# A change to a kernel

A Trainium2 kernel in Tile for eight cores. Each change is traced through the code before it is run; then its result is given, and at the end why.

## The inputs

From the reference program:

~~~python
kernel_name = 'mk_early_fusion_d1_tok_img1024_r4_a06761'
~~~

The reference program's inputs, by name, type and shape, before any split over the cores:

~~~text
x: bfloat16 [16, 3, 96, 96]
txt: bfloat16 [16, 77, 256]
L0_tok_ln1_g: bfloat16 [768]
L0_tok_ln1_b: bfloat16 [768]
L0_tok_W_proj: bfloat16 [768, 256]
L0_tok_b_proj: bfloat16 [256]
L0_tok_ln2_g: bfloat16 [256]
L0_tok_ln2_b: bfloat16 [256]
L0_tok_cls_token: bfloat16 [1, 1, 256]
L0_tok_pos_emb: bfloat16 [1, 37, 256]
L0_attn_w_attn: bfloat16 [768, 256]
L0_attn_w_proj: bfloat16 [256, 256]
L0_ffn_gate_w: bfloat16 [256, 8]
L0_ffn_w1: bfloat16 [8, 256, 1024]
L0_ffn_b1: bfloat16 [8, 1024]
L0_ffn_w2: bfloat16 [8, 1024, 256]
L0_ffn_b2: bfloat16 [8, 256]
~~~

## The kernel

This version passes the check below.

~~~python
import numpy as np
import ml_dtypes
import concourse.bass as bass
from concourse import mybir
from concourse.replica_groups import get_cc_xor_peer_info
BF = mybir.dt.bfloat16
F32 = mybir.dt.float32
F16 = mybir.dt.float16
U32 = mybir.dt.uint32
I32 = mybir.dt.int32
AF = mybir.ActivationFunctionType
ALU = mybir.AluOpType
AX = mybir.AxisListType
RANKS = ("core_a", "core_b", "hbm")
T = 114
CAP = 64
ZR = 101
NEG = -1.0e30
GROUP = [list(range(8))]
def input_shard_spec():
    return {
        "x": (RANKS, None, None, None),
        "txt": (RANKS, None, None),
    }
def _consts():
    n = np.arange(128)
    ident = np.eye(128, dtype=np.float32)
    mask = np.where(n[None, :] > n[:, None], NEG, 0.0).astype(np.float32)
    tri = (n[:, None] < n[None, :]).astype(np.float32)
    hm = (n[:, None] // 16 == np.arange(8)[None, :]).astype(np.float32)
    base = np.tile(float(CAP) * np.arange(8, dtype=np.float32), (128, 1))
    return np.concatenate([-ident, mask, tri, hm, base], 1)
def _slots():
    q, e, p = np.meshgrid(np.arange(4), np.arange(8), np.arange(16), indexing="ij")
    return (e * CAP + q * 16 + p).reshape(-1).astype(np.float16)[None].repeat(128, 0)
def kernel(tc, ins, outs):
    nc = tc.nc
    E = mybir.EngineType
    with tc.manual_schedule(engines={E.PE, E.DVE, E.Activation, E.SP}):
        _kernel(tc, nc, ins, outs)
def _kernel(tc, nc, ins, outs):
    V, S, P, PE = nc.vector, nc.scalar, nc.gpsimd, nc.tensor
    E = mybir.EngineType
    out = outs[0]
    g = {k[3:] if k.startswith("L0_") else k: v for k, v in ins.items()}
    cmat = _consts()
    cdram = nc.inline_tensor(cmat.astype(ml_dtypes.bfloat16), "cmat")
    e8_dram = nc.inline_tensor(np.arange(8, dtype=np.uint32)[None].repeat(128, 0), "e8c")
    io_dram = nc.inline_tensor(_slots(), "slotc")
    with tc.sbuf_pool(name="sb", bufs=1) as sb, tc.psum_pool(name="ps", bufs=7) as ps, tc.psum_pool(name="pd", bufs=1) as pd:
        def bank(shape, dt=F32):
            return ps.tile(shape, dt, name="bank", tag="bank")
        def row(ap):
            return ap.rearrange("(a d) -> a d", a=1)
        zero = sb.tile([128, 512], BF, name="zero")
        V.memset(zero[:], 0.0)
        ones = sb.tile([128, 128], BF, name="ones")
        V.memset(ones[:], 1.0)
        dummy = pd.tile([128, 512], F32, name="dummy")
        def warm(n, dep=None):
            for _ in range(n):
                rhs = zero[:] if dep is None else dep
                PE.matmul(dummy[0:128, 0 : rhs.free_size()], lhsT=zero[0 : rhs.partition_size(), 0:128], rhs=rhs, start=True, stop=True)
        x36 = sb.tile([36, 16, 6, 16], BF, name="x36")
        xw = sb.tile([36, 6, 16, 16], BF, name="xw")
        wt = sb.tile([128, 2, 3, 256], BF, name="wt")
        gb = sb.tile([128, 2, 2, 3], BF, name="gb")
        ident = sb.tile([128, 128], BF, name="ident")
        P.memset(ident[:], 1.0)
        P.affine_select(out=ident[:], in_=ident[:], pattern=[[1, 128]], compare_op=ALU.is_equal, fill=0.0, base=0, channel_multiplier=-1)
        epsT = sb.tile([128, 1], F32, name="epsT")
        P.memset(epsT[:], 1e-5)
        xc = sb.tile([128, 2, 3, 2, 64], BF, name="xc")
        xsq = sb.tile([128, 2, 3, 2, 64], BF, name="xsq")
        P.memset(xc[:], 0.0)
        P.memset(xsq[:], 0.0)
        wg = sb.tile([128, 2, 3, 256], F16, name="wg")
        hb = sb.tile([T, 2, 256], BF, name="hb")
        pb = sb.tile([T, 256], BF, name="pb")
        P.memset(pb[:], 0.0)
        cst = sb.tile([128, cmat.shape[1]], BF, name="cst")
        bpr = sb.tile([1, 256], BF, name="bpr")
        g2 = sb.tile([ZR, 256], BF, name="g2")
        wa = sb.tile([128, 6, 256], BF, name="wa")
        wp = sb.tile([128, 2, 256], BF, name="wp")
        gw = sb.tile([128, 2, 8], BF, name="gw")
        iota = sb.tile([T, 512], F16, name="iota")
        e8 = sb.tile([T, 8], U32, name="e8")
        b1n = sb.tile([8, 128], BF, name="b1n")
        b2r = sb.tile([1, 256], BF, name="b2r")
        w1 = sb.tile([128, 2, 1024], BF, name="w1")
        w2 = sb.tile([128, 8, 256], BF, name="w2")
        e01 = sb.tile([1, 2], BF, name="e01")
        P.memset(e01[:, 0:1], 0.0)
        P.memset(e01[:, 1:2], 1.0)
        S.preload_act_table_set("natural_log_exp_and_others")
        nc.sync.dma_start(out=x36[:].rearrange("p i w j -> p (i w j)"), in_=g["x"].rearrange("b c (h i) v -> (b c h) (i v)", i=16))
        nc.scalar.dma_start(out=gb[:, 0], in_=g["tok_ln1_g"].rearrange("(a p c) -> p a c", a=2, c=3))
        nc.sync.dma_start(out=wt[:].rearrange("p a c e -> p a (c e)"), in_=g["tok_W_proj"].rearrange("(a p c) e -> p a (c e)", a=2, c=3))
        nc.sync.dma_start(out=gb[:, 1], in_=g["tok_ln1_b"].rearrange("(a p c) -> p a c", a=2, c=3))
        nc.sync.dma_start(out=bpr[:], in_=row(g["tok_b_proj"]))
        nc.sync.dma_start(out=wa[:], in_=g["attn_w_attn"].rearrange("(j p) c -> p j c", p=128))
        nc.sync.dma_start(out=hb[37:T], in_=g["txt"].rearrange("b t d -> t b d"))
        nc.sync.dma_start(out=hb[0:1], in_=g["tok_cls_token"][0].unsqueeze(1).to_broadcast([1, 2, 256]))
        nc.sync.dma_start(out=hb[1:37], in_=g["tok_ln2_b"].rearrange("(a b d) -> a b d", a=1, b=1).to_broadcast([36, 2, 256]))
        nc.sync.dma_start(out=pb[0:37], in_=g["tok_pos_emb"][0])
        nc.sync.dma_start(out=g2[:], in_=row(g["tok_ln2_g"]).to_broadcast([ZR, 256]))
        nc.sync.dma_start(out=cst[:], in_=cdram[:, :])
        nc.sync.dma_start(out=wp[:], in_=g["attn_w_proj"].rearrange("(j p) c -> p j c", p=128))
        nc.sync.dma_start(out=gw[:], in_=g["ffn_gate_w"].rearrange("(k p) e -> p k e", p=128))
        nc.sync.dma_start(out=iota[:], in_=io_dram[0:T, :])
        nc.sync.dma_start(out=e8[:], in_=e8_dram[0:T, :])
        ex = bass.ds(nc.sync.partition_id(), 1)
        nc.sync.dma_start(out=b1n[:], in_=g["ffn_b1"][ex].rearrange("a (j p) -> (a j) p", p=128))
        nc.sync.dma_start(out=b2r[:], in_=g["ffn_b2"][ex])
        nc.sync.dma_start(out=w1[:], in_=g["ffn_w1"][ex].rearrange("a (k p) f -> p (a k) f", p=128))
        nc.sync.dma_start(out=w2[:], in_=g["ffn_w2"][ex].rearrange("a (k p) f -> p (a k) f", p=128))
        nident = cst[:, 0:128]
        mask = cst[:, 128:256]
        tri = cst[:, 256:384]
        hm = cst[:, 384:392]
        base = cst[:, 392:400]
        warm(7)
        xv = x36[:].rearrange("p i w j -> p w i j")
        V.tensor_copy(xw[:, 0:3], xv[:, 0:3])
        S.copy(xw[:, 3:5], xv[:, 3:5])
        P.tensor_copy(xw[:, 5:6], xv[:, 5:6])
        gf = sb.tile([128, 6], F32, name="gf")
        V.tensor_copy(gf[:], gb[:, 0].rearrange("p a c -> p (a c)"))
        xt_ps = [bank([128, 3, 2, 6, 6]) for _ in range(2)]
        for ih in range(2):
            for w in range(6):
                PE.matmul(
                    xt_ps[ih][:, :, :, :, w].rearrange("p c b h -> p b c h"),
                    lhsT=xw[:, w, ih * 8 : ih * 8 + 8, :].rearrange("p i j -> p (i j)"),
                    rhs=ident[0:36, 0:36].rearrange("p (b c h) -> p b c h", b=2, c=3),
                    start=True,
                    stop=True,
                )
        warm(2)
        def scale_w(eng, j):
            ih, c = j // 3, j % 3
            if eng is S:
                S.mul(wg[:, ih, c, :], wt[:, ih, c, :], gf[:, j : j + 1])
            else:
                V.tensor_scalar(wg[:, ih, c, :], wt[:, ih, c, :], gf[:, j : j + 1], None, op0=ALU.mult)
        def xin(t, ih):
            return t[:, ih].rearrange("p c b n -> p (c b) n")[:, :, 1:37], xt_ps[ih][:].rearrange("p c b h w -> p (c b) (h w)")
        scale_w(V, 0)
        V.tensor_copy(*xin(xc, 0))
        S.activation(*xin(xsq, 1), AF.Square)
        V.tensor_copy(*xin(xc, 1))
        S.activation(*xin(xsq, 0), AF.Square)
        for j in (1, 2, 3):
            scale_w(V, j)
        for j in (4, 5):
            scale_w(S, j)
        def tok(t, j):
            return t[:, j // 3, j % 3].rearrange("p b n -> p (b n)")[:, 0:ZR]
        su_ps = bank([ZR, 2])
        for j in range(6):
            PE.matmul(su_ps[:, 0:1], lhsT=tok(xc, j), rhs=ones[:, 0:1], start=(j == 0), stop=(j == 5))
        for j in range(6):
            PE.matmul(su_ps[:, 1:2], lhsT=tok(xsq, j), rhs=ones[:, 0:1], start=(j == 0), stop=(j == 5))
        z_ps = bank([ZR, 256])
        for j in range(6):
            PE.matmul(z_ps[:], lhsT=tok(xc, j), rhs=wg[:, j // 3, j % 3, :], start=(j == 0), stop=False)
        waT = sb.tile([128, 2, 768], BF, name="waT")
        def wa_t(half, c):
            t_ps = bank([128, 3, 128], BF)
            for jj in range(3):
                PE.transpose(t_ps[:, jj, :], wa[:, half * 3 + jj, c * 128 : c * 128 + 128], ident[:])
            return lambda: S.copy(waT[:, c, half * 384 : half * 384 + 384], t_ps[:].rearrange("p a b -> p (a b)"))
        gv_ps = bank([2, 256])
        for j in range(6):
            PE.matmul(gv_ps[:], lhsT=gb[:, :, j // 3, j % 3], rhs=wt[:, j // 3, j % 3, :], start=(j == 0), stop=False)
        PE.matmul(gv_ps[:], lhsT=e01[:], rhs=bpr[:], start=False, stop=True)
        wa_e = []
        st = sb.tile([ZR, 8], F32, name="st")
        sr = sb.tile([ZR, 2], F16, name="sr")
        var, vr0, l1, is2, nh1, s2 = (st[:, i : i + 1] for i in range(6))
        V.tensor_copy(st[:, 6:8], su_ps[:])
        V.tensor_tensor(s2, st[:, 6:7], st[:, 6:7], op=ALU.mult)
        V.tensor_scalar(sr[:, 0:1], st[:, 6:7], -1.0 / 768, None, op0=ALU.mult)
        V.scalar_tensor_tensor(vr0, s2, -1.0 / 768, st[:, 7:8], op0=ALU.mult, op1=ALU.add)
        V.tensor_scalar(var, vr0, 0.0, None, op0=ALU.max)
        S.activation(l1, var, AF.Ln, bias=epsT[0:ZR], scale=1.0 / 768)
        S.activation(sr[:, 1:2], l1, AF.Exp, scale=0.5)
        S.activation(is2, l1, AF.Exp, scale=-1.0)
        V.tensor_scalar(nh1, l1, -0.5, None, op0=ALU.mult)
        gv = sb.tile([2, 256], F16, name="gv")
        S.copy(gv[:], gv_ps[:])
        id16 = sb.tile([128, 128], F16, name="id16")
        P.tensor_copy(id16[:], ident[:])
        r_ps = bank([2, ZR], F16)
        PE.transpose(r_ps[:], sr[:], id16[0:ZR, 0:ZR])
        srT = sb.tile([2, ZR], F16, name="srT")
        V.tensor_copy(srT[:], r_ps[:])
        wa_e.append(wa_t(0, 0))
        wa_e.append(wa_t(0, 1))
        PE.matmul(z_ps[:], lhsT=srT[:], rhs=gv[:], start=False, stop=True)
        wa_e[0]()
        wa_e.append(wa_t(1, 0))
        wa_e.append(wa_t(1, 1))
        h = sb.tile([T, 2, 256], F32, name="h")
        P.tensor_tensor(h[:], hb[:], pb[:].unsqueeze(1).to_broadcast([T, 2, 256]), op=ALU.add)
        P.memset(g2[0:1], 0.0)
        P.memset(g2[64:65], 0.0)
        bs = sb.tile([ZR, 6], F32, name="bs")
        mv = sb.tile([ZR, 4], F32, name="mv")
        V.bn_stats(bs[:], z_ps[:])
        V.bn_aggr(mv[:, 0:2], bs[:])
        S.activation(mv[:, 2:3], mv[:, 1:2], AF.Ln, bias=epsT[0:ZR], scale=is2)
        S.activation(mv[:, 3:4], mv[:, 2:3], AF.Exp, scale=-0.5, bias=nh1)
        wa_e[1]()
        wa_e[2]()
        zg = sb.tile([ZR, 256], F32, name="zg")
        V.scalar_tensor_tensor(zg[:], z_ps[:], mv[:, 0:1], g2[:], op0=ALU.subtract, op1=ALU.mult)
        wpT = sb.tile([128, 2, 264], F16, name="wpT")
        wp_ps = bank([128, 2, 2, 128], BF)
        for c in range(2):
            for jj in range(2):
                PE.transpose(wp_ps[:, c, jj, :], wp[:, jj, c * 128 : c * 128 + 128], ident[:])
        cm_ps = bank([128, 8])
        for k in range(2):
            PE.matmul(cm_ps[:], lhsT=ones[:], rhs=gw[:, k, :], start=(k == 0), stop=(k == 1))
        gwc = sb.tile([128, 2, 8], F32, name="gwc")
        gwb = sb.tile([128, 2, 8], F16, name="gwb")
        for k in range(2):
            V.scalar_tensor_tensor(gwc[:, k, :], cm_ps[:], -1.0 / 256, gw[:, k, :], op0=ALU.mult, op1=ALU.add)
        xn = sb.tile([T, 2, 256], F16, name="xn")
        xnT = sb.tile([128, 2, 2, T], F16, name="xnT")
        lst = [(sb.tile([T, 6], F32, name=f"lb{b}"), sb.tile([T, 4], F32, name=f"lm{b}")) for b in range(2)]
        def add_h(b):
            V.scalar_tensor_tensor(h[0:37, b, :], zg[64 * b : 64 * b + 37, :], mv[64 * b : 64 * b + 37, 3:4], h[0:37, b, :], op0=ALU.mult, op1=ALU.add)
        def stats(b):
            V.bn_stats(lst[b][0][:], h[:, b, :])
        def aggr(b):
            V.bn_aggr(lst[b][1][:, 0:2], lst[b][0][:])
        def rstd(mm, n):
            S.activation(mm[:, 2:3], mm[:, 1:2], AF.Ln, bias=epsT[0:n], scale=1.0)
            S.activation(mm[:, 3:4], mm[:, 2:3], AF.Exp, scale=-0.5)
        hmx = sb.tile([128, 8, T], F16, name="hmx")
        P.tensor_copy(hmx[:], hm.unsqueeze(2).to_broadcast([128, 8, T]))
        id32 = sb.tile([128, 128], F32, name="id32")
        P.tensor_copy(id32[:], ident[:])
        own = [sb.tile([T, 256], BF, name=f"own{b}") for b in range(2)]
        allf = [sb.tile([T, 7, 256], BF, name=f"allf{b}") for b in range(2)]
        for b in range(2):
            P.memset(allf[b][:], 0.0)
        qT = sb.tile([128, 2, 2, T], F16, name="qT")
        kT = sb.tile([128, 2, 2, T], F16, name="kT")
        kx = sb.tile([128, 2, 2, 8, T], F16, name="kx")
        va = sb.tile([T, 2, 16, 17], F16, name="va")
        P.memset(va[:, :, :, 16:17], 1.0)
        hl = sb.tile([T, 2, 8], F32, name="hl")
        hT = sb.tile([128, 2, 2, T], F32, name="hT")
        def normed(b):
            V.tensor_scalar(xn[:, b, :], h[:, b, :], lst[b][1][:, 0:1], lst[b][1][:, 3:4], op0=ALU.subtract, op1=ALU.mult)
            t_ps = bank([128, 2, 128], F16)
            for c in range(2):
                PE.transpose(t_ps[:, c, 0:T], xn[:, b, c * 128 : c * 128 + 128], id16[0:T, 0:T])
            if b == 0:
                return lambda: V.tensor_copy(xnT[:, :, b, :], t_ps[:, :, 0:T])
            return lambda: S.copy(xnT[:, :, b, :], t_ps[:, :, 0:T])
        def h_t(b):
            t_ps = bank([128, 2, 128])
            for c in range(2):
                PE.transpose(t_ps[:, c, 0:T], h[:, b, c * 128 : c * 128 + 128], id32[0:T, 0:T])
            return lambda: S.copy(hT[:, b], t_ps[:, :, 0:T])
        def h_logits(b):
            l_ps = bank([T, 8])
            for c in range(2):
                PE.matmul(l_ps[:], lhsT=hT[:, b, c, :], rhs=gwc[:, c, :], start=(c == 0), stop=(c == 1))
            V.tensor_copy(hl[:, b, :], l_ps[:])
        def keys(b):
            k_ps = bank([128, 2, T])
            for hc in range(2):
                for c in range(2):
                    PE.matmul(k_ps[:, hc, :], lhsT=waT[:, c, 256 + hc * 128 : 384 + hc * 128], rhs=xnT[:, c, b], start=(c == 0), stop=(c == 1))
            S.copy(kT[:, b], k_ps[:])
        def queries(b):
            q_ps = bank([128, 2, T])
            for hc in range(2):
                for c in range(2):
                    PE.matmul(q_ps[:, hc, :], lhsT=waT[:, c, hc * 128 : hc * 128 + 128], rhs=xnT[:, c, b], start=(c == 0), stop=(c == 1))
            S.mul(qT[:, b], q_ps[:], 0.25)
        def values(b):
            v_ps = bank([T, 256])
            for c in range(2):
                PE.matmul(v_ps[:], lhsT=xnT[:, c, b, :], rhs=waT[:, c, 512:768], start=(c == 0), stop=(c == 1))
            S.copy(va[:, b, :, 0:16], v_ps[:].rearrange("p (h d) -> p h d", h=16))
        def mk_kx(b, hc, eng=V):
            eng.tensor_tensor(kx[:, b, hc], kT[:, b, hc].unsqueeze(1).to_broadcast([128, 8, T]), hmx[:], op=ALU.mult)
        warm(4)
        add_h(0)
        stats(0)
        aggr(0)
        add_h(1)
        rstd(lst[0][1], T)
        hT_e = h_t(0)
        warm(2)
        stats(1)
        wa_e[3]()
        xn_e = normed(0)
        aggr(1)
        rstd(lst[1][1], T)
        V.tensor_copy(gwb[:], gwc[:])
        hT_e()
        xn_e()
        warm(1)
        keys(0)
        xn_e = normed(1)
        xn_e()
        queries(0)
        hT_e = h_t(1)
        mk_kx(0, 0)
        keys(1)
        queries(1)
        mk_kx(0, 1)
        hT_e()
        mx = sb.tile([T, 2, 4, 4], BF, name="mx")
        pT = sb.tile([T, 2, 16, T], F16, name="pT")
        pM = sb.tile([T, 2, 16, T], F16, name="pM")
        on = sb.tile([T, 2, 256], F16, name="on")
        rec = sb.tile([T, 2, 16], F32, name="rec")
        oT = sb.tile([128, 2, 2, T], F16, name="oT")
        h2 = sb.tile([T, 2, 256], F32, name="h2")
        lg = sb.tile([T, 2, 8], F32, name="lg")
        o_ps = [None, None]
        jk = sb.tile([T, 4, T], BF, name="jk")
        def pass1(u):
            b, qd = u // 4, u % 4
            hc, e0 = qd // 2, (qd % 2) * 4
            s_ps = bank([T, 4, T])
            if u < 3:
                PE.matmul(s_ps[:], lhsT=ident[0:T, 0:T], rhs=mask[0:T, 0:T].unsqueeze(1).to_broadcast([T, 4, T]), start=True, stop=False)
            PE.matmul(s_ps[:], lhsT=qT[:, b, hc, :], rhs=kx[:, b, hc, e0 : e0 + 4, :], start=(u >= 3), stop=True)
            if u < 3:
                V.tensor_reduce(mx[:, b, qd, :], s_ps[:], axis=AX.X, op=ALU.max)
            else:
                for e in range(4):
                    V.tensor_tensor_reduce(jk[:, e, :], s_ps[:, e, :], mask[0:T, 0:T], scale=1.0, scalar=NEG, op0=ALU.add, op1=ALU.max, accum_out=mx[:, b, qd, e : e + 1])
        def pass2(u, parts=1, between=None):
            b, qd = u // 4, u % 4
            hc, e0, n = qd // 2, (qd % 2) * 4, 4 // parts
            for p in range(parts):
                st_ps = bank([T, n, T])
                for e in range(p * n, p * n + n):
                    PE.matmul(st_ps[:, e - p * n, :], lhsT=kx[:, b, hc, e0 + e, :], rhs=qT[:, b, hc, :], start=True, stop=False)
                    PE.matmul(st_ps[:, e - p * n, :], lhsT=mx[:, b, qd, e : e + 1].to_broadcast([T, T]), rhs=nident[0:T, 0:T], start=False, stop=True)
                sl = slice(qd * 4 + p * n, qd * 4 + p * n + n)
                S.activation(pT[:, b, sl, :], st_ps[:], AF.Exp)
                if p == 0 and between:
                    between()
                P.affine_select(out=pM[:, b, sl, :], in_=pT[:, b, sl, :], pattern=[[0, n], [1, T]], compare_op=ALU.is_ge, fill=0.0, base=0, channel_multiplier=-1)
        def pv(u):
            b, qd = u // 4, u % 4
            if qd == 0:
                o_ps[b] = bank([T, 16, 17])
            for e in range(4):
                hh = qd * 4 + e
                PE.matmul(o_ps[b][:, hh, :], lhsT=pM[:, b, hh, :], rhs=va[:, b, hh, :], start=True, stop=True)
        def norm(b):
            V.reciprocal(rec[:, b, :], o_ps[b][:, :, 16])
            V.tensor_tensor(on[:, b, :].rearrange("p (h d) -> p h d", h=16), o_ps[b][:, :, 0:16], rec[:, b, :].unsqueeze(2).to_broadcast([T, 16, 16]), op=ALU.mult)
        def o_t(b):
            t_ps = bank([128, 2, 128], F16)
            for c in range(2):
                PE.transpose(t_ps[:, c, 0:T], on[:, b, c * 128 : c * 128 + 128], id16[0:T, 0:T])
            S.copy(oT[:, b], t_ps[:, :, 0:T])
        def proj(b):
            y_ps = bank([T, 264])
            for c in range(2):
                PE.matmul(y_ps[:], lhsT=oT[:, b, c, :], rhs=wpT[:, c, :], start=(c == 0), stop=(c == 1))
            return y_ps
        pass1(0)
        mk_kx(1, 1, P)
        values(0)
        pass1(1)
        wg_ps = bank([128, 2, 8])
        for c in range(2):
            for k in range(2):
                PE.matmul(wg_ps[:, c, :], lhsT=wp[:, k, c * 128 : c * 128 + 128], rhs=gwb[:, k, :], start=(k == 0), stop=(k == 1))
        pass1(2)
        mk_kx(1, 0)
        S.copy(wpT[:, :, 0:256], wp_ps[:].rearrange("p c a b -> p c (a b)"))
        V.tensor_copy(wpT[:, :, 256:264], wg_ps[:])
        pass2(0)
        pass1(3)
        values(1)
        pass2(1)
        pass1(4)
        pass2(2)
        pass1(5)
        pv(0)
        pass2(3)
        pass1(6)
        pv(1)
        pass2(4)
        pass1(7)
        pv(2)
        pass2(5)
        pv(3)
        norm(0)
        pass2(6)
        pass2(7, 2, lambda: o_t(0))
        pv(4)
        h_logits(0)
        y0 = proj(0)
        pv(5)
        pv(6)
        m8 = sb.tile([T, 2, 8], F32, name="m8")
        ix = sb.tile([T, 2, 8], U32, name="ix")
        oh = sb.tile([T, 2, 8], BF, name="oh")
        D = sb.tile([T, 2, 512], F16, name="D")
        Dr = sb.tile([T, 2, 512], F16, name="Dr")
        xn2 = sb.tile([T, 2, 256], F16, name="xn2")
        rk = sb.tile([T, 2], F32, name="rk")
        junk = sb.tile([T, 2, 8], F32, name="junk")
        pr = sb.tile([T, 2, 4], F32, name="pr")
        sm = [sb.tile([T, 4], F32, name=f"sm{b}") for b in range(2)]
        sbn = [sb.tile([T, 6], F32, name=f"sbn{b}") for b in range(2)]
        def route(b, y_ps):
            V.tensor_tensor(lg[:, b, :], y_ps[:, 256:264], hl[:, b, :], op=ALU.add)
            V.tensor_tensor(h2[:, b, :], y_ps[:, 0:256], h[:, b, :], op=ALU.add)
            V.max(m8[:, b, :], lg[:, b, :])
        def route2(b):
            V.bn_stats(sbn[b][:], h2[:, b, :])
            V.max_index(ix[:, b, :], m8[:, b, :], lg[:, b, :])
            V.bn_aggr(sm[b][:, 0:2], sbn[b][:])
            V.tensor_tensor(oh[:, b, :], e8[:], ix[:, b, 0:1].to_broadcast([T, 8]), op=ALU.is_equal)
            V.tensor_scalar(xn2[:, b, :], h2[:, b, :], sm[b][:, 0:1], None, op0=ALU.subtract)
            rstd(sm[b], T)
        def slots(b):
            c_ps = bank([T, 8])
            PE.matmul(c_ps[:], lhsT=ones[0:1, 0:T], rhs=base[0:1, :], start=True, stop=False)
            if b == 1:
                PE.matmul(c_ps[:], lhsT=ones[0:T, 0:T], rhs=oh[:, 0, :], start=False, stop=False)
            PE.matmul(c_ps[:], lhsT=tri[0:T, 0:T], rhs=oh[:, b, :], start=False, stop=True)
            V.scalar_tensor_tensor(junk[:, b, :], c_ps[:], 1.0, oh[:, b, :], op0=ALU.mult, op1=ALU.mult, accum_out=rk[:, b : b + 1])
            V.tensor_scalar(Dr[:, b, :], iota[:], rk[:, b : b + 1], sm[b][:, 3:4], op0=ALU.is_equal, op1=ALU.mult)
        def prob(b):
            V.scalar_tensor_tensor(pr[:, b, 0:1], m8[:, b, 0:1], -1.0, sm[b][:, 3:4], op0=ALU.mult, op1=ALU.mult)
            S.activation(junk[:, b, :], lg[:, b, :], AF.Exp, bias=pr[:, b, 0:1], scale=sm[b][:, 3:4], accum_out=pr[:, b, 1:2])
        xd = sb.tile([128, 8, 2, 4, 16], F16, name="xd")
        d_ps = [None, None]
        def dispatch(b):
            for c in range(2):
                if b == 0:
                    d_ps[c] = bank([128, 4, 8, 16])
                PE.matmul(d_ps[c][:], lhsT=xn2[:, b, c * 128 : c * 128 + 128], rhs=Dr[:, b, :], start=(b == 0), stop=(b == 1))
        U = sb.tile([128, 2, 4, T], F16, name="U")
        def u_t(b):
            u_ps = bank([128, 4, T], F16)
            for q in range(4):
                PE.transpose(u_ps[:, q, :], D[:, b, q * 128 : q * 128 + 128], id16[0:T, 0:T])
            return u_ps
        route(0, y0)
        pv(7)
        norm(1)
        h_logits(1)
        warm(1)
        o_t(1)
        route2(0)
        slots(0)
        y1 = proj(1)
        dispatch(0)
        route(1, y1)
        route2(1)
        prob(0)
        warm(2, xn2[:, 0, :])
        slots(1)
        warm(2)
        dispatch(1)
        for c in range(2):
            src = d_ps[c][:].rearrange("p q e s -> p e q s")
            if c == 0:
                V.tensor_copy(xd[:, :, c], src)
            else:
                S.copy(xd[:, :, c], src)
        prob(1)
        for b in range(2):
            V.reciprocal(pr[:, b, 2:3], pr[:, b, 1:2])
        for b in range(2):
            V.tensor_scalar(D[:, b, :], iota[:], rk[:, b : b + 1], None, op0=ALU.is_equal)
        for b in range(2):
            V.tensor_copy(U[:, b], u_t(b)[:])
        n_ps = bank([1, 8])
        for b in range(2):
            PE.matmul(n_ps[:], lhsT=ones[0:T, 0:1], rhs=oh[:, b, :], start=(b == 0), stop=(b == 1))
        most = sb.tile([1, 1], I32, name="most")
        V.tensor_reduce(most[:], n_ps[:], axis=AX.X, op=ALU.max)
        bt_ps = bank([128, 8], BF)
        PE.transpose(bt_ps[:], b1n[:], ident[0:8, 0:8])
        b1 = sb.tile([128, 8], F32, name="b1")
        V.tensor_copy(b1[:], bt_ps[:])
        ov = out.rearrange("(r b) t d -> t b r d", b=2)
        xr = sb.tile([128, 8, 2, 64], F16, name="xr")
        yd = sb.tile([128, 4, 256], BF, name="yd")
        yr = sb.tile([128, 4, 256], BF, name="yr")
        with tc.collective(replica_groups=GROUP, shared_outs=[xr[:], yr[:], allf[0][:], allf[1][:]], sems=4) as cc:
            s1, s2, s3, s4 = cc.sems
            n1 = cc.remote_dma_broadcast_einops(
                xr[:].rearrange("p r k c -> p r (k c)"), xd[:].rearrange("p r k q c -> p r (k q c)"), remote_sem=s1, rearrange="R p S c -> S p R c"
            )
            cc.wait_inc(s1, n1, acquire=[xr[:]])
            hT2 = sb.tile([128, 8, 4, 8, 16], BF, name="hT2")
            ya = [bank([128, 256]) for _ in range(4)]
            for q in range(4):
                PE.matmul(ya[q][:], lhsT=ones[0:1, :], rhs=b2r[:], start=True, stop=False)
            warm(4, xd[:, :, 0])
            def second(f, q):
                PE.matmul(ya[q][:], lhsT=hT2[:, f, q].rearrange("a r p -> a (r p)"), rhs=w2[:, f, :], start=False, stop=(f == 7))
            for f in range(8):
                f_ps = bank([128, 8, 4, 16])
                for k in range(2):
                    PE.matmul(f_ps[:], lhsT=w1[:, k, f * 128 : f * 128 + 128], rhs=xr[:, :, k, :], start=(k == 0), stop=(k == 1))
                S.activation(hT2[:, f].rearrange("a q r p -> a r q p"), f_ps[:], AF.Gelu, bias=b1[:, f : f + 1])
                if f >= 2:
                    for q in range(4):
                        second(f - 2, q)
            for q in range(4):
                second(6, q)
                second(7, q)
                if q % 2 == 0:
                    V.tensor_copy(yd[:, q, :], ya[q][:])
                else:
                    S.copy(yd[:, q, :], ya[q][:])
            n2 = cc.remote_dma_broadcast_einops(yr[:], yd[:], remote_sem=s2, rearrange="R (S p) q c -> S (R p) q c")
            cc.wait_inc(s2, n2, acquire=[yr[:]])
            full = nc.values_load(most[0:1, 0:1], engines=[E.PE, E.DVE, E.Activation, E.SP, E.Pool], min_val=0, max_val=2 * T)
            with tc.If(full > CAP, preferred_fallthrough_block=False):
                fx = sb.tile([128, 2, 2, T], F16, name="fx")
                for b in range(2):
                    V.tensor_scalar(xn2[:, b, :], xn2[:, b, :], sm[b][:, 3:4], None, op0=ALU.mult)
                    t_ps = bank([128, 2, T], F16)
                    for c in range(2):
                        PE.transpose(t_ps[:, c, :], xn2[:, b, c * 128 : c * 128 + 128], id16[0:T, 0:T])
                    V.tensor_copy(fx[:, :, b], t_ps[:])
                fb1 = sb.tile([8, 128], BF, name="fb1")
                fb2 = sb.tile([1, 256], BF, name="fb2")
                fbt = sb.tile([128, 8], F32, name="fbt")
                fw1 = sb.tile([128, 2, 1024], BF, name="fw1")
                fw2 = sb.tile([128, 8, 256], BF, name="fw2")
                fh = sb.tile([128, 8, 2, T], BF, name="fh")
                co = sb.tile([T, 2], F32, name="co")
                ne = sb.tile([T, 1], F32, name="ne")
                ef = sb.tile([T, 2], F32, name="ef")
                V.tensor_copy(ef[:], ix[:, :, 0])
                V.memset(ne[:], 0.0)
                with tc.For_i(0, 8, 1) as e:
                    es = bass.ds(e, 1)
                    nc.sync.dma_start(out=fb1[:], in_=g["ffn_b1"][es].rearrange("a (j p) -> (a j) p", p=128))
                    nc.sync.dma_start(out=fb2[:], in_=g["ffn_b2"][es])
                    nc.sync.dma_start(out=fw1[:], in_=g["ffn_w1"][es].rearrange("a (k p) f -> p (a k) f", p=128))
                    nc.sync.dma_start(out=fw2[:], in_=g["ffn_w2"][es].rearrange("a (k p) f -> p (a k) f", p=128))
                    t_ps = bank([128, 8], BF)
                    PE.transpose(t_ps[:], fb1[:], ident[0:8, 0:8])
                    V.tensor_copy(fbt[:], t_ps[:])
                    for f in range(8):
                        f_ps = bank([128, 2, T])
                        for k in range(2):
                            PE.matmul(f_ps[:], lhsT=fw1[:, k, f * 128 : f * 128 + 128], rhs=fx[:, k], start=(k == 0), stop=(k == 1))
                        S.activation(fh[:, f], f_ps[:], AF.Gelu, bias=fbt[:, f : f + 1])
                    for b in range(2):
                        y_ps = bank([T, 256])
                        PE.matmul(y_ps[:], lhsT=ones[0:1, 0:T], rhs=fb2[:], start=True, stop=False)
                        for f in range(8):
                            PE.matmul(y_ps[:], lhsT=fh[:, f, b, :], rhs=fw2[:, f, :], start=False, stop=(f == 7))
                        V.tensor_scalar(co[:, b : b + 1], ef[:, b : b + 1], ne[:], pr[:, b, 2:3], op0=ALU.is_equal, op1=ALU.mult)
                        V.scalar_tensor_tensor(h2[:, b, :], y_ps[:], co[:, b : b + 1], h2[:, b, :], op0=ALU.mult, op1=ALU.add)
                    V.tensor_scalar(ne[:], ne[:], 1.0, None, op0=ALU.add)
                for b in range(2):
                    V.memset(pr[:, b, 2:3], 0.0)
            warm(5, hT2[:, 7])
            for b in range(2):
                c_ps = bank([T, 256])
                for q in range(4):
                    PE.matmul(c_ps[:], lhsT=U[:, b, q, :], rhs=yr[:, q, :], start=(q == 0), stop=(q == 3))
                V.scalar_tensor_tensor(own[b][:], c_ps[:], pr[:, b, 2:3], h2[:, b, :], op0=ALU.mult, op1=ALU.add)
                nc.sync.dma_start(out=ov[:, b, 0], in_=own[b][:])
            for arm in tc.SwitchCoreId([E.Pool], n=512):
                me = arm.logical % 8
                if me:
                    to = get_cc_xor_peer_info(arm.logical, me, node_id_4=arm.node_id_4)
                    for b, sem in enumerate((s3, s4)):
                        cc.remote_dma(allf[b][:, me - 1, :], own[b][:], remote_sem=sem, pid=to.peer_pid, routing_id=to.peer_routing_id, dma_engine_mask=to.peer_dma_mask)
                else:
                    masks = [get_cc_xor_peer_info(arm.logical ^ r, r, node_id_4=arm.node_id_4).peer_dma_mask for r in range(1, 8)]
                    for b, sem in enumerate((s3, s4)):
                        cc.wait_inc(sem, sum(m.bit_count() for m in masks), acquire=[allf[b][:]])
        nc.sync.dma_start(out=ov[:, 0, 1:8], in_=allf[0][:])
        nc.scalar.dma_start(out=ov[:, 1, 1:8], in_=allf[1][:])
~~~

## The check

Each version is built for the chip and then run in the instruction-level simulator with its race detector on. The run must end, and the outputs must be finite and agree with the reference within bounds. A version can fail by a data race, a semaphore race, a deadlock, NaN or inf, wrong values, a read of memory that it has not written, or a refusal by the build. The simulator fills memory that was never written with NaN and refuses most reads of bytes that still belong to an earlier tile. Tile gives a tile its slot at its first write; tiles of one tag take their slots in the order in which the code first writes them, while other ready work may be reordered; a deadlock over slots is found when the kernel is built.

## Change 1, to the kernel above

~~~diff
--- before.py
+++ after.py
@@ -410,6 +410,9 @@
         y0 = proj(0)
         pv(5)
         pv(6)
+        bt_ps = bank([128, 8], BF)
+        PE.transpose(bt_ps[:], b1n[:], ident[0:8, 0:8])
+        b1 = sb.tile([128, 8], F32, name="b1")
         m8 = sb.tile([T, 2, 8], F32, name="m8")
         ix = sb.tile([T, 2, 8], U32, name="ix")
         oh = sb.tile([T, 2, 8], BF, name="oh")
@@ -464,9 +467,11 @@
         o_t(1)
         route2(0)
         slots(0)
+        P.tensor_scalar(D[:, 0, :], iota[:], rk[:, 0:1], None, op0=ALU.is_equal)
         y1 = proj(1)
         dispatch(0)
         route(1, y1)
+        V.tensor_copy(b1[:], bt_ps[:])
         route2(1)
         prob(0)
         warm(2, xn2[:, 0, :])
@@ -480,21 +485,22 @@
             else:
                 S.copy(xd[:, :, c], src)
         prob(1)
+        S.preload_act_table_set("gelu_and_others")
+        ya = [bank([128, 256]) for _ in range(4)]
+        for q in range(4):
+            PE.matmul(ya[q][:], lhsT=ones[0:1, :], rhs=b2r[:], start=True, stop=False)
+        warm(1, xd[:, :, 0])
+        u_ps = [u_t(b) for b in range(2)]
+        V.tensor_scalar(D[:, 1, :], iota[:], rk[:, 1:2], None, op0=ALU.is_equal)
         for b in range(2):
-            V.reciprocal(pr[:, b, 2:3], pr[:, b, 1:2])
-        for b in range(2):
-            V.tensor_scalar(D[:, b, :], iota[:], rk[:, b : b + 1], None, op0=ALU.is_equal)
-        for b in range(2):
-            V.tensor_copy(U[:, b], u_t(b)[:])
+            V.tensor_copy(U[:, b], u_ps[b][:])
         n_ps = bank([1, 8])
         for b in range(2):
             PE.matmul(n_ps[:], lhsT=ones[0:T, 0:1], rhs=oh[:, b, :], start=(b == 0), stop=(b == 1))
         most = sb.tile([1, 1], I32, name="most")
         V.tensor_reduce(most[:], n_ps[:], axis=AX.X, op=ALU.max)
-        bt_ps = bank([128, 8], BF)
-        PE.transpose(bt_ps[:], b1n[:], ident[0:8, 0:8])
-        b1 = sb.tile([128, 8], F32, name="b1")
-        V.tensor_copy(b1[:], bt_ps[:])
+        for b in range(2):
+            V.reciprocal(pr[:, b, 2:3], pr[:, b, 1:2])
         ov = out.rearrange("(r b) t d -> t b r d", b=2)
         xr = sb.tile([128, 8, 2, 64], F16, name="xr")
         yd = sb.tile([128, 4, 256], BF, name="yd")
@@ -506,10 +512,7 @@
             )
             cc.wait_inc(s1, n1, acquire=[xr[:]])
             hT2 = sb.tile([128, 8, 4, 8, 16], BF, name="hT2")
-            ya = [bank([128, 256]) for _ in range(4)]
-            for q in range(4):
-                PE.matmul(ya[q][:], lhsT=ones[0:1, :], rhs=b2r[:], start=True, stop=False)
-            warm(4, xd[:, :, 0])
+            warm(1)
             def second(f, q):
                 PE.matmul(ya[q][:], lhsT=hT2[:, f, q].rearrange("a r p -> a (r p)"), rhs=w2[:, f, :], start=False, stop=(f == 7))
             for f in range(8):
~~~

### Trace

1. The diff, hunk by hunk.
- Hunk 1: `bt_ps`, its transpose and the `b1` tile move up, after `pv(6)`. This touches tag `bank` (7 slots), `b1n` and `ident`.
- Hunk 2: `P.tensor_scalar(D[:, 0, :], ...)` is new after `slots(0)`, on Pool, reading `iota` and `rk[:, 0:1]`. `V.tensor_copy(b1[:], bt_ps[:])` moves to after `route(1, y1)`.
- Hunk 3: after `prob(1)` come a preload of `gelu_and_others`, the four `ya` banks with their bias matmuls, `warm(1, xd[:, :, 0])`, and `u_ps = [u_t(b) for b in range(2)]`. Next are the write of `D[:, 1, :]`, the two `U` copies, `n_ps` and `most`, and the reciprocals last.
- Hunk 4: inside the collective the old `ya` block is removed, and `warm(4, xd[:, :, 0])` becomes `warm(1)`.

2. Hunk 1, operands. `b1n` is filled by `nc.sync.dma_start(out=b1n[:], ...)` near the top, and `ident` by Pool at the start. The output is [128, 8] BF for a BF input, one bank. `b1` is written by `V.tensor_copy(b1[:], bt_ps[:])` and first read as `bias=b1[:, f : f + 1]` inside the collective, which is later in the code.

3. Hunk 1, slots. Does holding `bt_ps` longer starve the seven `bank` slots?
- When `bt_ps` is first written, `o_ps[1]` (still to be filled by `pv(7)`) and `y0` are live. That makes 3 with `bt_ps`.
- `route(0, y0)` ends `y0` and `norm(1)` ends `o_ps[1]`.
- `h_logits(1)`, `o_t(1)` and `slots(0)` each take one bank, ended by a V or S instruction right after it.
- `proj(1)` and `dispatch(0)` bring the long-lived set to `bt_ps`, `y1`, `d_ps[0]`, `d_ps[1]`: 4. Even with those three short-lived banks not yet released the count is 7, and their readers wait on nothing later.
- `route(1, y1)` and the `b1` copy then end two more.
No cycle forms here.

4. Hunk 2, the Pool instruction. `iota` and `D` are F16 in SBUF, and `rk[:, 0:1]` is a [T, 1] F32 scalar in SBUF. The Trainium skill's PSUM page bars GpSimd from PSUM, and no operand is there. `rk[:, 0:1]` is written as `accum_out=rk[:, b : b + 1]` with b = 0 in `slots(0)`, the call just above. `D` is declared before this point, so the name exists. Tile supplies the wait from V to Pool. The shape is 114 by 512 on both sides. Pool writes columns 0 to 511 of each of the 114 rows of `D`, which is index 0 only.

5. Hunk 3, table load. Does any Exp or Ln follow the preload of the gelu set? `prob(1)` holds the last `AF.Exp`, and it precedes the preload. `rstd(sm[1], T)` is in `route2(1)`, earlier. Afterwards S runs copies and `AF.Gelu`. The ScalarE page says copy is in every set, so this ordering is sound.

6. Hunk 3, `ya`. Each of the four has its own bank, opened by `start=True` and continued by `second(f, q)` with `start=False`. `first_mm` clears bits only in the written bank, and no other tile shares that bank while `ya` is live. `warm` writes `dummy` in pool `pd`. `b2r` comes from a DMA near the top. `xd[:, :, 0]` has 8·4·16 = 512 columns and is written by the `c == 0` copy above, so the `warm` operand is filled.

7. Slots around `ya`. `d_ps[0]` and `d_ps[1]` end with the two `xd` copies, which need only `dispatch(1)`. Then 4 (`ya`) + 2 (`u_ps`) + 1 (`n_ps`) = 7. The first `f_ps` needs an eighth slot and waits for `u_ps[0]` to be released by the copy into `U[:, 0]`. That copy stands earlier on V and does not depend on `f_ps`. There is no deadlock.

8. Hunk 3, the transposes. Who writes `D[:, 1, :]` before `u_t(1)` reads it? The list `u_ps = [u_t(b) for b in range(2)]` runs to the end before the next line.
- Trip b = 0: four times `PE.transpose(u_ps[:, q, :], D[:, 0, q * 128 : ...], ...)`, q = 0 to 3, columns 0 to 511. Pool wrote these in step 4, and Tile orders PE behind Pool.
- Trip b = 1: the same four transposes on `D[:, 1, 0:128]` up to `D[:, 1, 384:512]`.
The only writer of index 1 is `V.tensor_scalar(D[:, 1, :], iota[:], rk[:, 1:2], ...)`, one line below the list.

9. Could another write cover index 1? The old loop that wrote `D[:, b, :]` for both b is removed. `Dr` is a separate tile, written in `slots(b)`. No memset of `D` appears. Pool's instruction names index 0 alone. So the bytes of `D[:, 1, :]` have no earlier writer under any name, and `D` comes from pool `sb` with its own tag.

10. Could the scheduler put the V write first? Tile takes dependencies from the traced order: the transpose is traced as a read ahead of the write, so the pair is a write-after-read. V therefore waits for PE to finish the four transposes. PE and DVE are also named in `manual_schedule`. The synchronisation thus enforces the wrong order, and this is not a race. PE does not wait for V, so it is not a hang either.

11. Effect. The four transposes of trip b = 1 read 114 × 512 F16 elements that were never written, which the simulator holds as NaN. If the run carried on, `V.tensor_copy(U[:, 1], u_ps[1][:])` would carry NaN into `U[:, 1]`. The matmul `lhsT=U[:, b, q, :]` would take it into `own[1]` and the output.

12. The rest. `n_ps` reads `oh`, written in both `route2` calls. The reciprocals read `pr[:, b, 1:2]` from `prob(b)` and precede the first use of `pr[:, b, 2:3]`. In hunk 4 the removed lines carry no explicit wait, and `ya` is still bound when `second` uses it.

13. Weighing. The build should find slots and operands in order by steps 3, 4 and 7. The read in step 8 is met on every schedule, because the dependency in step 10 fixes it. The forecast is a read of never-written memory at `u_t(1)`; NaN in an output would be its later symptom.

Verdict before the run: it reads memory that it has not written, or goes out of bounds (chance of passing: 3 in 100).

### Result

The version produced NaN or inf.

~~~text
concourse.bass_interp.WorkerFailure: Worker process crashed during simulation: 1 (exit code 1), 2 (exit code 1), 3 (exit code 1), 4 (exit code 1), 5 (exit code 1), 6 (exit code 1), 7 (exit code 1), 8 (exit code 1)
Worker 1 raised bass_rust.NonfiniteError: bank_684 has 58368 nan elements, 100%
(The other workers' errors are in this exception's `raised`, and on stderr.)
~~~

## Trying a fix

Step 8 already found it: `u_t(1)` transposes `D[:, 1, :]` one line above its only writer. The message's `bank_684` is likely the bank of that trip: 58368 is 114 × 512, and 128 × 4 × 114 gives the same count, hence 100% NaN.

~~~diff
--- before.py
+++ after.py
@@ -491,6 +491,6 @@
             PE.matmul(ya[q][:], lhsT=ones[0:1, :], rhs=b2r[:], start=True, stop=False)
         warm(1, xd[:, :, 0])
+        V.tensor_scalar(D[:, 1, :], iota[:], rk[:, 1:2], None, op0=ALU.is_equal)
         u_ps = [u_t(b) for b in range(2)]
-        V.tensor_scalar(D[:, 1, :], iota[:], rk[:, 1:2], None, op0=ALU.is_equal)
         for b in range(2):
             V.tensor_copy(U[:, b], u_ps[b][:])
~~~

The write of `D[:, 1, :]` is now traced before both trips of `u_t`, so PE waits for V, and index 0 is still written by Pool. The write needs only `iota` and `rk[:, 1:2]`, both ready after `slots(1)`, so no cycle arises. Bank order is unchanged: four `ya`, two `u_ps` and `n_ps` make seven. The remaining risk is a second fault that the NaN hid, such as one in the Pool comparison or the moved `ya` banks. Chance of passing: 90 in 100.

The patched version passed the check.

The pass confirms that tracing the `D[:, 1, :]` write before `u_t(1)` cures the fault; it was not run on a chip. The patch gives up nothing of the change: VectorE keeps its program order, and for the bytes of `D` that it reads, `u_t(0)` still waits on Pool's write alone. The count 58368 fits the output of both `u_t` trips, so it does not by itself pick trip b = 1; the order of the code does.

## Why change 1 failed

The deciding rule is that Tile takes dependencies from the traced order; the NaN fill is the simulator's. Before the change, one loop wrote both indices of `D` ahead of both calls of `u_t`, and that order protected the transposes.

On a chip (not run) the transposes would take leftover SBUF bytes into `U[:, 1]`, used as `lhsT=U[:, b, q, :]` for `own[1]`, so the code shows harm: wrong values for the second batch item.

The trace in hindsight. The forecast had the right fault and place, but the run reported it as NaN and not as a read of unwritten memory. Step 8 decided it; step 9 closed the search for another writer, and step 10 showed that synchronisation keeps the wrong order rather than racing or hanging. These three hold.

The result settles where the fault shows: in the bank that the transposes write, before `U` or an output. The pass of the patched version, which keeps the moved `ya` and `bt_ps`, supports steps 3 and 7 on slots.

To carry over. When a loop that wrote both halves of a tile is split or moved to other engines, find for each index the writer that stands ahead of its read in code order; a list comprehension runs every trip before the next line, and Tile preserves that order even when it is wrong.
